# A change to a kernel

A Trainium2 kernel in raw Bass. Each change is traced through the code before it is run; then its result is given, and at the end why.

## The inputs

The reference program's inputs, by name, type and shape:

~~~text
L0_attn_x: float32 [32, 256, 128]
L0_attn_Wkqv: float32 [16, 128, 264]
L0_attn_bkqv: float32 [16, 264]
L0_attn_Wp: float32 [128, 128]
L0_attn_bp: float32 [128]
L0_ffn_gate_w: float32 [16, 128]
L0_ffn_e_bias: float32 [16]
L0_ffn_gate_proj: float32 [16, 64, 128]
L0_ffn_up_proj: float32 [16, 64, 128]
L0_ffn_down_proj: float32 [16, 128, 64]
L0_ffn_shared_gate_w: float32 [64, 128]
L0_ffn_shared_up_w: float32 [64, 128]
L0_ffn_shared_down_w: float32 [128, 64]
L1_attn_wq: float32 [128, 128]
L1_attn_wk: float32 [128, 128]
L1_attn_wv: float32 [128, 128]
L1_attn_wo: float32 [128, 128]
L1_ffn_w1: float32 [128, 512]
L1_ffn_b1: float32 [512]
L1_ffn_w2: float32 [512, 128]
L1_ffn_b2: float32 [128]
~~~

## The kernel

This version passes the check below. Parts that the changes do not touch are left out, as marked.

~~~python
from contextlib import ExitStack
import concourse.bass as bass
from concourse import mybir
ALU = mybir.AluOpType
ACT = mybir.ActivationFunctionType
F32 = mybir.dt.float32
BF16 = mybir.dt.bfloat16
F32R = mybir.dt.float32r
AX_X = mybir.AxisListType.X
P = 128
H = 16
DH = P // H
N = 256
TB = N // P
VW = DH + 1
LN_EPS = 1e-5
E = 16
# ... lines 18 to 25 left out
CHUNK = 512
TC = CHUNK // P
WIDTH = 512
WB = WIDTH // P
# ... lines 30 to 32 left out
C_IDENT, C_MASK, C_ZSUM, C_LAST, C_WIDTH = 0, P, 2 * P, 3 * P, 4 * P
R_BP, R_EB, R_B2, R_WIDTH = 0, P, P + E, 2 * P + E
ROWS = 32
def after(engine, semaphore, count):
    if isinstance(count, int) and count <= 0:
        return
    engine.wait_ge(semaphore, count)
# ... lines 40 to 43 left out
class Names:
    def __init__(self, nc, stack):
        self.nc, self.stack = nc, stack
    def sb(self, name, shape, dt=F32):
        return self.stack.enter_context(self.nc.sbuf_tensor(name, shape, dt))
    def ps(self, name, shape, dt=F32):
        return self.stack.enter_context(self.nc.psum_tensor(name, shape, dt))
    def sem(self, name):
        return self.stack.enter_context(self.nc.semaphore(name))
def load_and_fold(nc, io, keep, tiles):
    with ExitStack() as stack:
        m = Names(nc, stack)
# ... lines 56 to 62 stand in the diff
        gate_rows = m.sb("gate_rows", [P, PAIRS, P])
# ... lines 64 to 72 left out
        eps = m.sb("eps_attn", [P, 1])
        bank = [m.ps(f"prep{i}", [P, 512]) for i in range(8)]
        ident_in, consts_in = m.sem("ident_in"), m.sem("consts_in")
        small_in, late_in = m.sem("small_in"), m.sem("late_in")
# ... lines 77 to 82 left out
        stats_done, var_done, std_done, inverted = m.sem("stats_done0"), m.sem("var_done0"), m.sem("std_done0"), m.sem("inverted0")
        bank_full, read_by_dve, read_by_act = m.sem("bank_full"), m.sem("read_by_dve"), m.sem("read_by_act")
        jobs = []
        DVE_COPY, ACT_COPY, ROUND, FOLD = range(4)
        def job(kind, parts, cols, items, dst):
            jobs.append((kind, parts, cols, items, dst))
        def transposes(kind, sources, dst, parts=P):
            items = [(slice(P * i, P * i + s.shape[0]), s, None) for i, s in enumerate(sources)]
            cols = P * len(sources) if sources[0].shape[0] == P else sources[0].shape[0]
            job(kind, parts, cols, items, dst)
        zsum = consts[:, C_ZSUM:C_ZSUM + P]
# ... lines 94 to 101 left out
        turned = len(jobs)
# ... lines 103 to 105 left out
                (keep.fold_hi[:, 4 * g:4 * g + 4, :], keep.fold_lo[:, 4 * g:4 * g + 4, :]))
# ... lines 107 to 113 stand in the diff
                transposes(ROUND, [rows[:, j, :] for j in range(j0, j0 + 4)], tuple(t[:, j0:j0 + 4, :] for t in pair))
# ... lines 115 to 117 left out
        down = down_cols[:, 0:E, :].rearrange("p (j e) i -> p j (e i)", e=2)
# ... lines 119 to 126 left out
        with nc.Block() as block:
            @block.sync
            def _(sp):
# ... lines 130 to 132 left out
                sp.dma_start(wkqv[:, 0:4, :], w[:, 0:4, :]).then_inc(wkqv_in[0], 16)
                row = lambda name: io[name].rearrange("(a n) -> a n", a=1)
                for dst, src in (
                    (bq_rows[:, :], io["L0_attn_bkqv"][:, P:2 * P]),
                    (bv_row[:, :].rearrange("a (h e) -> a h e", h=H),
                     io["L0_attn_bkqv"][:, 2 * P:2 * P + DH].rearrange("(a h) e -> a h e", a=1)),
# ... lines 139 to 145 stand in the diff
                    sp.dma_start(wkqv[:, 4 * g:4 * g + 4, :], w[:, 4 * g:4 * g + 4, :]).then_inc(wkqv_in[g], 16)
# ... lines 147 to 149 left out
                sp.dma_start(shared_rows[0:INTER, :], io["L0_ffn_shared_gate_w"]).then_inc(gate_in, 16)
# ... lines 151 to 156 left out
                for dst, src in (
# ... lines 158 to 162 left out
                    (keep.wp[:, :], io["L0_attn_Wp"]),
# ... lines 164 to 170 stand in the diff
                nc.gpsimd.memset(ones_row[:, :], 1.0).then_inc(ones_set, 1)
                for g in range(H // 4):
                    flat = lambda part: part[:, 4 * g:4 * g + 4, :].rearrange("p a b -> p (a b)")
                    pool.wait_ge(read_by_act, by_act(turned + g))
# ... lines 175 to 180 left out
            def _(pe):
                pe.wait_ge(ident_in, 16)
                pe.wait_ge(consts_in, 16)
# ... lines 184 to 190 stand in the diff
                        pe.wait_ge(ones_set, 1)
# ... lines 192 to 244 left out
            def _(dve):
# ... lines 246 to 250 left out
                def aggregates(some):
                    dve.wait_ge(stats_done, some[-1] + 1)
                    for t in some:
                        v.bn_aggr(keep.mv[:, t, :], keep.stats[:, t, :]).then_inc(var_done, 1)
# ... lines 255 to 258 left out
                for n, (kind, parts, cols, items, dst) in enumerate(jobs):
# ... lines 260 to 266 stand in the diff
                    if kind in (ACT_COPY, FOLD):
# ... lines 268 to 290 left out
        std, eps = m.sb(f"std_{name}", [P, tiles]), m.sb(f"eps_{name}", [P, 1])
# ... lines 292 to 295 left out
            def _(act):
                act.wait_ge(eps_set, 1)
                nc.scalar.activation(std[:, :], keep.mv[:, :, 1], ACT.Sqrt, bias=eps[:, 0:1]).then_inc(std_done, 1)
            @block.vector
            def _(dve):
                nc.vector.memset(eps[:, :], LN_EPS).then_inc(eps_set, 1)
                dve.wait_ge(std_done, 1)
                nc.vector.reciprocal(keep.rstd[:, :], std[:, :]).then_inc(inverted, 1)
                dve.wait_ge(inverted, 1)
                nc.vector.scalar_tensor_tensor(out=keep.shift[:, :], in0=keep.mv[:, :, 0], scalar=-1.0,
                                               in1=keep.rstd[:, :], op0=ALU.mult, op1=ALU.mult)
def causal_attention(nc, keep, batches):
    pairs = batches // 2
    PT = 2 * TB
# ... lines 310 to 320 left out
        xh = m.sb("xh0", [P, PT, P])
        xTs = m.sb("xTs0", [P, W2])
# ... lines 323 to 336 left out
        part_stats = m.sb("part_stats0", [P, PT, 6])
        part_mv = m.sb("part_mv0", [P, PT, 2])
# ... lines 339 to 341 left out
        o_ps = m.ps("o_ps0", [P, 512])
        misc = m.ps("misc0", [P, 512])
        set_up, cleared, stats_done = m.sem("set_up"), m.sem("cleared"), m.sem("stats_done1")
        v_cleared, var_done, mv_kept = m.sem("v_cleared0"), m.sem("var_done1"), m.sem("mv_kept1")
        xh_done, xh_turned, xTs_done = m.sem("xh_done"), m.sem("xh_turned"), m.sem("xTs_done")
# ... lines 347 to 351 left out
        o_copied, o_turned, rec_done, attn_done = m.sem("o_copied"), m.sem("o_turned"), m.sem("rec_done"), m.sem("attn_done")
        attn_turned, attnT_done, proj_ready, res_done = m.sem("attn_turned"), m.sem("attnT_done"), m.sem("proj_ready"), m.sem("res_done")
# ... lines 354 to 435 left out
        def pe_turn_attn(pe, p):
            pe.wait_ge(attn_done, (p + 1) * PT)
            for t in range(PT):
                last = nc.tensor.transpose(misc[:, t * P:(t + 1) * P], attn[:, t, :], keep.ident)
            last.then_inc(attn_turned, 1)
        def pe_project(pe, p):
            pe.wait_ge(attnT_done, p + 1)
            for t in range(PT):
                last = nc.tensor.matmul(misc[:, t * P:(t + 1) * P], attnT[:, t * P:(t + 1) * P], keep.wp[:, :],
                                        start=True, stop=True)
            last.then_inc(proj_ready, 1)
# ... lines 447 to 470 left out
        def act_attnT(act, p):
            act.wait_ge(attn_turned, p + 1)
            after(act, proj_ready, p)
            nc.scalar.copy(attnT[:, :], misc[:, :]).then_inc(attnT_done, 1)
# ... lines 475 to 527 left out
        def dve_copy_o(dve, p, g):
            dve.wait_ge(pv_done, (p * GROUPS + g + 1) * 2)
            after(dve, o_turned, p * PT)
            nc.vector.tensor_copy(o[:, :, g, :], o_ps[:, :].rearrange("p (a n) -> p a n", a=2)).then_inc(o_copied, 1)
# ... lines 532 to 540 left out
        def dve_residual(dve, p):
            dve.wait_ge(proj_ready, p + 1)
            dve.wait_ge(bp_added, p + 1)
            xs = keep.x[:, bass.ds(p * PT, PT), :]
            nc.vector.tensor_tensor(xs, misc[:, :].rearrange("p (t d) -> p t d", t=PT), xs, ALU.add
                                    ).then_inc(res_done, 1)
        def dve_stats(p):
            for t in range(PT):
                nc.vector.bn_stats(part_stats[:, t, :], keep.x[:, p * PT + t, :]).then_inc(stats_done, 1)
        def dve_aggregate(p):
            for t in range(PT):
                nc.vector.bn_aggr(part_mv[:, t, :], part_stats[:, t, :]).then_inc(var_done, 1)
        def dve_keep_moments(p):
            nc.vector.tensor_copy(keep.mv[:, bass.ds(p * PT, PT), :], part_mv[:, :, :]).then_inc(mv_kept, 1)
        def over_turns(engine, body):
            turns = pairs // 2
            def turn(r, first, last):
                for i in range(2):
                    body(2 * r + i, i, first and i == 0, last and i == 1)
# ... lines 560 to 565 left out
        END = pairs - 1
# ... lines 567 to 699 left out
def over_pairs(engine, pairs, body):
    body(0, True)
    if pairs > 1:
        body(1, False)
    if pairs > 2:
        with engine.Fori(2, pairs) as p:
            body(p, False)
# ... lines 707 to 713 left out
def moe(nc, keep, tiles):
    chunks = tiles // TC
    pairs = chunks // 2
# ... lines 717 to 719 left out
    RING, LAG, PIECE, XRING = 3, 2, 2, 4
# ... lines 721 to 732 left out
    with ExitStack() as stack:
        m = Names(nc, stack)
        xh = m.sb("xh1", [P, 2, TC, P])
        xTs = m.sb("xTs1", [P, XRING, CHUNK])
# ... lines 737 to 762 left out
        part_stats = m.sb("part_stats1", [P, TC, 6])
        part_mv = m.sb("part_mv1", [P, TC, 2])
# ... lines 765 to 767 left out
        y_ps = m.ps("y_ps", [P, 512])
        xh_done, xh_turned, xTs_done = m.sem("xh_done1"), m.sem("xh_turned1"), m.sem("xTs_done1")
# ... lines 770 to 776 left out
        down_done, res_done, stats_done = m.sem("down_done"), m.sem("res_done2"), m.sem("stats_done2")
        var_done, ahead_done = m.sem("var_done2"), m.sem("ahead_done")
# ... lines 779 to 931 left out
        def dve_residual(dve, c):
            dve.wait_ge(down_done, (c + 1) * BLOCKS)
            xs = keep.x[:, c * TC:(c + 1) * TC, :]
            nc.vector.tensor_tensor(xs, y_ps[:, :].rearrange("p (t d) -> p t d", t=TC), xs, ALU.add).then_inc(res_done, 1)
        def dve_stats(dve, c):
            dve.wait_ge(res_done, c + 1)
            for t in range(TC):
                nc.vector.bn_stats(part_stats[:, t, :], keep.x[:, c * TC + t, :]).then_inc(stats_done, 1)
        def dve_aggregate(dve, c):
            dve.wait_ge(stats_done, (c + 1) * TC)
            for t in range(TC):
                nc.vector.bn_aggr(keep.mv[:, c * TC + t, :], part_stats[:, t, :]).then_inc(var_done, 1)
        with nc.Block() as block:
# ... lines 945 to 1043 left out
            def _(dve):
# ... lines 1045 to 1074 left out
                        dve_route(dve, of_pair, part)
# ... lines 1076 to 1082 stand in the diff
    PITCH = 64
# ... lines 1084 to 1089 left out
    TURN = 3
    PRODUCTS = (0, 1, 2, 3)
    ROWS_BY_SCALAR = (0, 3)
# ... lines 1093 to 1098 stand in the diff
        xTs = m.sb("xTs3", [P, N])
# ... lines 1100 to 1108 left out
        rec = m.sb("rec3", [P, TB, H])
# ... lines 1110 to 1117 stand in the diff
        r_ps = [m.ps(f"r_ps{n}", [P, 512]) for n in range(2)]
# ... lines 1119 to 1122 left out
        inverse = spread(256, 128, "p (a j s h) -> p a j s h", a=2, s=2, h=H)
# ... lines 1124 to 1130 stand in the diff
        sides_done, inverse_done, masked_done, far_done = S_("sides_done"), S_("inverse_done"), S_("masked_done"), S_("far_done")
        inv_hi_done, rows_done, rows_turned, rowsT_done = S_("inv_hi_done"), S_("rows_done"), S_("rows_turned"), [S_(f"rowsT_done{n}") for n in range(2)]
        pair_ready, dist_done, u_done = S_("pair_ready"), S_("dist_done"), S_("u_done")
        raised = S_("raised")
# ... lines 1135 to 1140 stand in the diff
            return (i * HP + p) % RING
# ... lines 1142 to 1145 left out
        def pe_turn_x(pe, b):
            pe.wait_ge(xh_done, (b + 1) * TB)
# ... lines 1148 to 1152 left out
            last.then_inc(xh_turned, 1)
        def pe_qkv(pe, b, j):
            pe.wait_ge(xT_done, b + 1)
# ... lines 1156 to 1158 left out
                             stop=True).then_inc(qkv_ready, 1)
# ... lines 1160 to 1165 stand in the diff
                    at = (side * TB + j) * P
# ... lines 1167 to 1169 left out
        def pe_pairs(pe, b, p, i):
            pe.wait_ge(rowsT_done[p % 2], b * (HP // 2) + p // 2 + 1)
# ... lines 1172 to 1182 left out
        def pe_values(pe, b, g, i):
            pe.wait_ge(w_done, b * HP + 2 * g + 2)
            if g == 0:
# ... lines 1186 to 1191 stand in the diff
                    at = q % 2 * W2 + j * N
# ... lines 1193 to 1196 left out
        def pe_turn_o(pe, b, j, i, users):
            pe.wait_ge(o_copied, (b + 1) * 2)
            pe.wait_ge(hi_done, users * TB)
            pe.wait_ge(qkv_taken, users * TB)
            after(pe, attn_done, b * TB + j)
            for g in range(GROUPS):
                last = nc.tensor.transpose(misc[:, g * P:(g + 1) * P], o[:, i, g, j * P:(j + 1) * P], keep.ident)
            last.then_inc(o_turned, 1)
        def pe_turn_attn(pe, b):
            pe.wait_ge(attn_done, (b + 1) * TB)
            for j in range(TB):
                last = nc.tensor.transpose(misc[:, j * P:(j + 1) * P], attn[:, j, :], keep.ident)
            last.then_inc(attn_turned, 1)
        def pe_project(pe, b):
            pe.wait_ge(attnT_done, b + 1)
            for j in range(TB):
# ... lines 1213 to 1218 stand in the diff
                t = b * TB + j
                nc.scalar.activation(xh[:, j, :], keep.x[:, t, :], ACT.Identity, bias=keep.shift_col(t),
                                     scale=keep.rstd_col(t)).then_inc(xh_done, 1)
        def act_xT(act, b):
            act.wait_ge(xh_turned, b + 1)
            after(act, qkv_ready, b * TB)
            nc.scalar.copy(xTs[:, :], misc[:, 0:N]).then_inc(xT_done, 1)
# ... lines 1226 to 1255 left out
        def act_weights(act, b, p, i, logarithm):
            pair = u[:, slot(i, p), :]
            whole = p in PRODUCTS
            if logarithm:
                act.wait_ge(sum_done, b * HP + p + 1)
                nc.scalar.activation(pair, pair, ACT.Ln, bias=1.0 if whole else 0.0).then_inc(ln_done, 1)
            else:
                act.wait_ge(ln_done, b * HP + p + 1)
                nc.scalar.activation(pair, pair, ACT.Exp, scale=-1.0 if whole else -2.0).then_inc(w_done, 1)
        def act_attnT(act, b):
# ... lines 1266 to 1271 stand in the diff
        def pool_product(pool, b, p, i):
            pool.wait_ge(u_done, b * HP + p + 1)
            before = spare_user(b, p)
# ... lines 1275 to 1338 left out
        def dve_copy_o(dve, b, n, i):
            dve.wait_ge(pv_done, b * GROUPS + 2 * n + 2)
            after(dve, o_turned, (b - TURN + 1) * TB)
            nc.vector.tensor_copy(o[:, i, 2 * n:2 * n + 2, :], o_ps[:, :].rearrange("p (g n) -> p g n", g=2)
                                  ).then_inc(o_copied, 1)
        def dve_normalise(dve, b, j):
# ... lines 1345 to 1352 left out
        def dve_residual(dve, b):
            dve.wait_ge(proj_ready, b + 1)
# ... lines 1355 to 1378 stand in the diff
        with nc.Block() as block:
            @block.tensor
            def _(pe):
# ... lines 1382 to 1384 left out
# ... lines 1385 to 1391 stand in the diff
                            pe_pairs(pe, *following, i if p + 1 < HP else (i + 1) % TURN)
# ... lines 1393 to 1405 left out
                        if two_before:
# ... lines 1407 to 1410 left out
                            if p == PROJECT_AT:
                                pe_project(pe, b - 2)
# ... lines 1413 to 1429 stand in the diff
# ... lines 1430 to 1432 left out
# ... lines 1433 to 1443 stand in the diff
                    if one_after:
                        act_xT(act, b + 1)
                    for p in range(0, HP, 2):
                        if one_before:
# ... lines 1448 to 1455 stand in the diff
                            act_attnT(act, b - 2)
                        if one_after and p == 4:
# ... lines 1458 to 1468 stand in the diff
# ... lines 1469 to 1471 left out
# ... lines 1472 to 1479 stand in the diff
                        pool_sum(pool, b, p, i)
                over_batches(pool, body)
            @block.vector
            def _(dve):
# ... lines 1484 to 1488 left out
# ... lines 1489 to 1519 stand in the diff
                            dve_normalise(dve, b - 2, p - BACK_AT - 1)
# ... lines 1521 to 1525 left out
                        following = next_pair(b, p, one_after)
# ... lines 1527 to 1662 stand in the diff
        self.mv = m.sb("mv", [P, tiles, 2])
# ... lines 1664 to 1666 left out
        self.ident_f = m.sb("ident", [P, P])
# ... lines 1668 to 1674 stand in the diff
# ... lines 1675 to 1683 left out
    def rstd_col(self, t):
        return self.rstd[:, bass.ds(t, 1)] if not isinstance(t, int) else self.rstd[:, t:t + 1]
def two_blocks(nc, io, out, batches, stop=9):
    tiles = batches * TB
    with ExitStack() as stack:
        keep = Kept(Names(nc, stack), tiles)
        with ExitStack() as first:
# ... lines 1691 to 1694 left out
            if stop >= 2:
                rstd_of_all(nc, keep, tiles, "moe")
# ... lines 1697 to 1706 stand in the diff
            @block.sync
            def _(sp):
                y = out.rearrange("b (j p) d -> p (b j) d", p=P)
                sp.dma_start(y, keep.x[:, :, :]).then_inc(stored, 16)
                sp.wait_ge(stored, 16)
# ... lines 1712 to 1734 left out
    io = {name: nc.dram_tensor(name, a.shape, mybir.dt.from_np(a.dtype), kind="ExternalInput").ap()
          for name, a in arrays.items()}
# ... lines 1737 to 1741 left out
~~~

## The check

Each version is built for the chip and then run in the instruction-level simulator with its race detector on. The run must end, and the outputs must be finite and agree with the reference within bounds. A version can fail by a data race, a semaphore race, a deadlock, NaN or inf, wrong values, a read of memory that it has not written, or a refusal by the build. The simulator fills memory that was never written with NaN and refuses most reads of bytes that still belong to an earlier tile.

## Change 1, to the kernel above

~~~diff
--- before.py
+++ after.py
@@ -56,7 +56,6 @@
         consts = m.sb("consts_sb", [P, C_WIDTH])
         wkqv = m.sb("wkqv", [P, H, 2 * P + DH])
         bq_rows = m.sb("bq_rows", [H, P])
-        b1_rows = m.sb("b1_rows", [WB, P])
         bias_row = m.sb("bias_row", [1, R_WIDTH])
         bv_row = m.sb("bv_row", [1, P])
         ones_row = m.sb("ones_row", [1, P])
@@ -107,7 +106,6 @@
         job(DVE_COPY, P, P, [(slice(0, P), zsum, wkqv[:, :, 2 * P:2 * P + DH]),
                              (slice(0, P), consts[0:1, C_LAST:C_LAST + P], bv_row[:, :])], keep.wv0[:, :])
         job(DVE_COPY, P, R_WIDTH, [(slice(0, R_WIDTH), ones_row[:, :], bias_row[:, :])], keep.biases[:, :])
-        transposes(DVE_COPY, [b1_rows[:, :]], keep.b1T[:, :])
         gates = len(jobs)
         for rows, pair in ((gate_rows, keep.gateT), (up_rows, keep.upT)):
             for j0 in (0, 4):
@@ -139,7 +137,6 @@
                     (bias_row[:, R_BP:R_BP + P], row("L0_attn_bp")),
                     (bias_row[:, R_EB:R_EB + E], row("L0_ffn_e_bias")),
                     (bias_row[:, R_B2:R_B2 + P], row("L1_ffn_b2")),
-                    (b1_rows[:, :], io["L1_ffn_b1"].rearrange("(w p) -> w p", p=P)),
                 ):
                     sp.dma_start(dst, src).then_inc(small_in, 16)
                 for g in range(1, H // 4):
@@ -164,7 +161,7 @@
                 ):
                     sp.dma_start(dst, src).then_inc(late_in, 16)
                 sp.wait_ge(late_in, 16 * 6)
-                sp.wait_ge(small_in, 16 * 6)
+                sp.wait_ge(small_in, 16 * 5)
             @block.gpsimd
             def _(pool):
                 nc.gpsimd.memset(eps[:, :], LN_EPS).then_inc(eps_set, 1)
@@ -184,7 +181,7 @@
                 for n, (kind, parts, cols, items, dst) in enumerate(jobs):
                     i = n % 8
                     if n == 0:
-                        pe.wait_ge(small_in, 16 * 6)
+                        pe.wait_ge(small_in, 16 * 5)
                     elif n < turned:
                         pe.wait_ge(wkqv_in[(n - 1) // 2], 16)
                     elif n == biased:
@@ -260,7 +257,7 @@
                     i = n % 8
                     if n == turned:
                         stats(range(0, tiles // 2))
-                    if n == turned + H // 4 + 3:
+                    if n == turned + H // 4 + 2:
                         stats(range(tiles // 2, tiles))
                         aggregates(range(0, tiles // 2))
                         aggregates(range(tiles // 2, tiles))
@@ -1076,7 +1073,7 @@
                 dve_residual(dve, chunks - 1)
                 dve_stats(dve, chunks - 1)
                 dve_aggregate(dve, chunks - 1)
-def hyperbolic_attention(nc, keep, batches):
+def hyperbolic_attention_and_mlp(nc, io, keep, y_dram, batches):
     GROUP = 4
     GROUPS = H // GROUP
     HP = H // 2
@@ -1093,6 +1090,8 @@
     EARLY_ROWS = 5
     VALUES_AT = (2, 3, 4, 5)
     BACK_AT, ATTN_AT, PROJECT_AT = 4, 6, 7
+    TURN_X4_AT, HIDDEN_AT = 2, 3
+    HW = WB // 2
     with ExitStack() as stack:
         m = Names(nc, stack)
         xh = m.sb("xh3", [P, TB, P])
@@ -1110,8 +1109,21 @@
         attn = m.sb("attn3", [P, TB, P])
         attnT = m.sb("attnT3", [P, N])
         twos = m.sb("twos", [P, 4])
-        part_stats = m.sb("part_stats3", [P, TB, 6])
-        part_mv = m.sb("part_mv3", [P, TB, 2])
+        part_stats = m.sb("part_stats3", [P, TURN, TB, 6])
+        part_mv = m.sb("part_mv3", [P, TURN, TB, 2])
+        eps = m.sb("eps4", [P, 1])
+        std4 = m.sb("std4", [P, TURN, TB])
+        rstd4 = m.sb("rstd4", [P, TURN, TB])
+        xh4 = m.sb("xh4", [P, TURN, TB, P])
+        xT4 = m.sb("xT4", [P, N])
+        hidden = m.sb("hidden", [P, WB, N])
+        w1_rows = m.sb("w1_rows", [P, WIDTH])
+        w1 = m.sb("w1", [P, WIDTH])
+        w2 = m.sb("w2", [P, WB, P])
+        b1_row = m.sb("b1_row", [1, WIDTH])
+        zsum = m.sb("zsum4", [P, P])
+        last_row = m.sb("last_row4", [1, P])
+        ones_row = m.sb("ones_row4", [1, P])
         d_ps = m.ps("d_ps", [P, 2 * W2])
         i_ps = m.ps("i_ps", [P, 2 * W2])
         o_ps = m.ps("o_ps3", [P, 512])
@@ -1124,7 +1136,7 @@
         far = spread(384, 64, "p (a j h) -> p a j h", a=2, h=H)
         S_ = m.sem
         zeroed, v_cleared, stats_done = S_("zeroed"), S_("v_cleared"), S_("stats_done3")
-        var_done, mv_kept = S_("var_done3"), S_("mv_kept3")
+        var_done = S_("var_done3")
         xh_done, xh_turned, xT_done, qkv_ready = S_("xh_done3"), S_("xh_turned3"), S_("xT_done3"), S_("qkv_ready")
         hi_done, qkv_taken = S_("hi_done"), S_("qkv_taken")
         norm2_done, split_done, gap_done = S_("norm2_done"), S_("split_done"), S_("gap_done")
@@ -1135,6 +1147,10 @@
         prod_done, root_done, sum_done, ln_done, w_done, pv_done = S_("prod_done"), S_("root_done"), S_("sum_done3"), S_("ln_done"), S_("w_done"), S_("pv_done3")
         o_copied, o_turned, rec_done, attn_done = S_("o_copied3"), S_("o_turned3"), S_("rec_done3"), S_("attn_done3")
         attn_turned, attnT_done, proj_ready, res_done = S_("attn_turned3"), S_("attnT_done3"), S_("proj_ready3"), S_("res_done3")
+        weights_in, w1_ready, w1_folded, rows_set = S_("weights_in4"), S_("w1_ready"), S_("w1_folded"), S_("rows_set4")
+        std4_done, rstd4_done, xh4_done, x4_turned = S_("std4_done"), S_("rstd4_done"), S_("xh4_done"), S_("x4_turned")
+        xT4_done, h_ready, relu_done = S_("xT4_done"), S_("h_ready"), S_("relu_done")
+        y_ready, y_done, y_stored = S_("y_ready"), S_("y_done"), S_("y_stored")
         def spare_user(b, p):
             return (b, p - SPARE) if p >= SPARE else (b - 1, p + SPARE if p + SPARE < HP else p)
         def slot(i, p):
@@ -1160,6 +1176,7 @@
         def pe_turn_rows(pe, b, p):
             if p == 0:
                 pe.wait_ge(rows_done, b + 1)
+                after(pe, relu_done, 2 * (b - 4))
             after(pe, rowsT_done[p % 2], b * (HP // 2) + p // 2)
             for side in range(2):
                 for j in range(TB):
@@ -1186,6 +1203,8 @@
                 pe.wait_ge(qkv_taken, (b + 1) * TB)
             if g % 2 == 0:
                 after(pe, o_copied, b * 2 + g // 2)
+            if g == 0:
+                after(pe, y_done, b - 3)
             for j in range(TB):
                 for q in range(GROUP):
                     out = o_ps[q * ROWS:(q + 1) * ROWS, (g % 2) * N:(g % 2 + 1) * N]
@@ -1213,6 +1232,41 @@
                 last = nc.tensor.matmul(misc[:, N + j * P:N + (j + 1) * P], attnT[:, j * P:(j + 1) * P],
                                         keep.qkvoT[:, 3, :], start=True, stop=True)
             last.then_inc(proj_ready, 1)
+        def pe_fold_w1(pe):
+            pe.wait_ge(weights_in, 16 * 5)
+            nc.tensor.matmul(o_ps[:, :], zsum[:, :], w1_rows[:, :], start=True, stop=False)
+            nc.tensor.matmul(o_ps[:, :], last_row[:, :], b1_row[:, :], start=False, stop=True).then_inc(w1_ready, 1)
+        def pe_turn_x4(pe, b, i, rows_read):
+            pe.wait_ge(xh4_done, (b + 1) * TB)
+            pe.wait_ge(rowsT_done[0], rows_read)
+            after(pe, relu_done, 2 * b)
+            for j in range(TB):
+                last = nc.tensor.transpose(r_ps[0][:, j * P:(j + 1) * P], xh4[:, i, j, :], keep.ident)
+            last.then_inc(x4_turned, 1)
+        def pe_hidden(pe, b, half, rows_read):
+            if half == 0:
+                pe.wait_ge(w1_folded, 1)
+            pe.wait_ge(xT4_done, b + 1)
+            if half == 0:
+                pe.wait_ge(rowsT_done[1], rows_read)
+                after(pe, relu_done, 2 * b - 1)
+            for n in range(HW):
+                w = half * HW + n
+                last = nc.tensor.matmul(r_ps[1 - half][:, n * N:(n + 1) * N], w1[:, w * P:(w + 1) * P], xT4[:, :], start=True,
+                                        stop=True)
+            last.then_inc(h_ready, 1)
+        def pe_y(pe, b, copies):
+            pe.wait_ge(o_copied, copies)
+            pe.wait_ge(relu_done, 2 * (b + 1))
+            after(pe, y_done, b)
+            for j in range(TB):
+                out = o_ps[:, N + j * P:N + (j + 1) * P]
+                nc.tensor.matmul(out, ones_row[:, :], keep.biases[0:1, R_B2:R_B2 + P], start=(j == 0), stop=False,
+                                 skip_group_check=True)
+                for w in range(WB):
+                    last = nc.tensor.matmul(out, hidden[:, w, j * P:(j + 1) * P], w2[:, w, :], start=False,
+                                            stop=(w == WB - 1), skip_group_check=True)
+            last.then_inc(y_ready, 1)
         def act_norm(act, b):
             after(act, xh_turned, b)
             for j in range(TB):
@@ -1266,6 +1320,22 @@
             act.wait_ge(attn_turned, b + 1)
             after(act, proj_ready, b)
             nc.scalar.copy(attnT[:, :], misc[:, 0:N]).then_inc(attnT_done, 1)
+        def act_fold_w1(act):
+            act.wait_ge(w1_ready, 1)
+            act.wait_ge(rows_set, 3)
+            nc.scalar.copy(w1[:, :], o_ps[:, :]).then_inc(w1_folded, 1)
+        def act_std4(act, b, i):
+            act.wait_ge(var_done, (b + 1) * TB)
+            nc.scalar.activation(std4[:, i, :], part_mv[:, i, :, 1], ACT.Sqrt, bias=eps[:, 0:1]).then_inc(std4_done, 1)
+        def act_xT4(act, b):
+            act.wait_ge(x4_turned, b + 1)
+            after(act, h_ready, 2 * b)
+            nc.scalar.copy(xT4[0:P - 1, :], r_ps[0][0:P - 1, 0:N]).then_inc(xT4_done, 1)
+        def act_relu(act, b, half):
+            act.wait_ge(h_ready, 2 * b + half + 1)
+            after(act, y_ready, b)
+            dst = hidden[:, half * HW:(half + 1) * HW, :].rearrange("p w n -> p (w n)")
+            nc.scalar.activation(dst, r_ps[1 - half][:, :], ACT.Relu).then_inc(relu_done, 1)
         def pool_sum(pool, b, p, i):
             pool.wait_ge(root_done, b * HP + p + 1)
             nc.gpsimd.tensor_tensor(u[:, slot(i, p), :], u[:, slot(i, p), :], spare[:, p % SPARE, :], ALU.add).then_inc(sum_done, 1)
@@ -1355,24 +1425,38 @@
             xs = keep.x[:, bass.ds(b * TB, TB), :]
             nc.vector.tensor_tensor(xs, misc[:, N:2 * N].rearrange("p (t d) -> p t d", t=TB), xs, ALU.add
                                     ).then_inc(res_done, 1)
-        def dve_stats(b):
+        def dve_stats(b, i):
             for j in range(TB):
-                nc.vector.bn_stats(part_stats[:, j, :], keep.x[:, b * TB + j, :]).then_inc(stats_done, 1)
-        def dve_aggregate(b):
+                nc.vector.bn_stats(part_stats[:, i, j, :], keep.x[:, b * TB + j, :]).then_inc(stats_done, 1)
+        def dve_aggregate(b, i):
             for j in range(TB):
-                nc.vector.bn_aggr(part_mv[:, j, :], part_stats[:, j, :]).then_inc(var_done, 1)
-        def dve_keep_moments(b):
-            nc.vector.tensor_copy(keep.mv[:, bass.ds(b * TB, TB), :], part_mv[:, :, :]).then_inc(mv_kept, 1)
+                nc.vector.bn_aggr(part_mv[:, i, j, :], part_stats[:, i, j, :]).then_inc(var_done, 1)
+        def dve_rstd4(dve, b, i):
+            dve.wait_ge(std4_done, b + 1)
+            nc.vector.reciprocal(rstd4[:, i, :], std4[:, i, :]).then_inc(rstd4_done, 1)
+        def dve_norm4(dve, b, i):
+            dve.wait_ge(rstd4_done, b + 1)
+            after(dve, x4_turned, b - TURN + 1)
+            for j in range(TB):
+                nc.vector.tensor_scalar(xh4[:, i, j, :], keep.x[:, b * TB + j, :], part_mv[:, i, j, 0:1], rstd4[:, i, j:j + 1],
+                                        ALU.subtract, ALU.mult).then_inc(xh4_done, 1)
+        def dve_y(dve, b):
+            dve.wait_ge(y_ready, b + 1)
+            xs = keep.x[:, bass.ds(b * TB, TB), :]
+            nc.vector.tensor_tensor(xs, o_ps[:, N:2 * N].rearrange("p (t d) -> p t d", t=TB), xs, ALU.add
+                                    ).then_inc(y_done, 1)
         def over_batches(engine, body):
             def turn(r, some):
                 for i in range(some):
                     b = TURN * r + i
                     known = isinstance(b, int)
-                    body(b, i, not known or b >= 1, not known or b >= 2, not known or b >= 3, not known or b + 1 < batches,
-                         not known or b + 2 < batches)
+                    before = lambda n: not known or b >= n
+                    behind = lambda n: not known or b + n < batches
+                    body(b, i, before(1), before(2), before(3), before(4), before(5), behind(1), behind(2))
             whole = batches // TURN
-            turn(0, TURN)
-            with engine.Fori(1, whole) as r:
+            for r in range(2):
+                turn(r, TURN)
+            with engine.Fori(2, whole) as r:
                 turn(r, TURN)
             turn(whole, batches % TURN)
         END = batches - 1
@@ -1385,7 +1469,8 @@
                 for p in range(EARLY_ROWS):
                     pe_turn_rows(pe, 0, p)
                 pe_pairs(pe, 0, 0, 0)
-                def body(b, i, one_before, two_before, three_before, one_after, two_after):
+                pe_fold_w1(pe)
+                def body(b, i, one_before, two_before, three_before, four_before, five_before, one_after, two_after):
                     for p in range(HP):
                         following = next_pair(b, p, one_after)
                         if following:
@@ -1413,17 +1498,46 @@
                         if one_after:
                             for r in {6: (2,), 7: (4,)}.get(p, ()):
                                 pe_turn_rows(pe, b + 1, r)
+                        if four_before and p == TURN_X4_AT:
+                            pe_turn_x4(pe, b - 4, (i - 4) % TURN, (b + 1) * (HP // 2))
+                        if four_before and p == HIDDEN_AT:
+                            for half in range(2):
+                                pe_hidden(pe, b - 4, half, (b + 1) * (HP // 2))
+                        if four_before and p == HP - 1:
+                            pe_y(pe, b - 4, 2 * b)
                 over_batches(pe, body)
-                def finish(b):
-                    after(pe, res_done, b)
-                    for j in range(TB):
-                        pe_turn_o(pe, b, j, b % TURN, batches)
-                    pe_turn_attn(pe, b)
-                    pe_project(pe, b)
-                finish(END - 1)
+                after(pe, res_done, END - 1)
+                def turn_o(b, j):
+                    pe_turn_o(pe, b, j, b % TURN, batches)
+                def hidden_of(b):
+                    for half in range(2):
+                        pe_hidden(pe, b, half, batches * (HP // 2))
+                def turn_x4(b):
+                    pe_turn_x4(pe, b, b % TURN, batches * (HP // 2))
+                copies = 2 * batches
+                for j in range(TB):
+                    turn_o(END - 1, j)
+                turn_x4(END - 3)
+                pe_turn_attn(pe, END - 1)
+                hidden_of(END - 3)
+                pe_project(pe, END - 1)
+                pe_y(pe, END - 3, copies - 2)
                 for g in range(GROUPS):
                     pe_values(pe, END, g, END % TURN)
-                finish(END)
+                after(pe, res_done, END)
+                turn_o(END, 0)
+                turn_x4(END - 2)
+                turn_o(END, 1)
+                pe_turn_attn(pe, END)
+                hidden_of(END - 2)
+                pe_project(pe, END)
+                turn_x4(END - 1)
+                pe_y(pe, END - 2, copies)
+                hidden_of(END - 1)
+                turn_x4(END)
+                pe_y(pe, END - 1, copies)
+                hidden_of(END)
+                pe_y(pe, END, copies)
             @block.scalar
             def _(act):
                 act_norm(act, 0)
@@ -1433,11 +1547,12 @@
                 for j in range(TB):
                     act_hi(act, 0, j)
                 copy_rows(act, 0, ROWS_BY_SCALAR[0], 0)
+                act_fold_w1(act)
                 def weights(b, i, p):
                     for logarithm in (True, False):
                         for n in range(2):
                             act_weights(act, b, p + n, i, logarithm)
-                def body(b, i, one_before, two_before, three_before, one_after, two_after):
+                def body(b, i, one_before, two_before, three_before, four_before, five_before, one_after, two_after):
                     copy_rows(act, b, ROWS_BY_SCALAR[1], i)
                     if one_before:
                         nc.scalar.preload_act_table_set("natural_log_exp_and_others")
@@ -1448,8 +1563,15 @@
                             weights(b - 1, (i - 1) % TURN, p)
                         if one_after and p in (0, 2):
                             act_hi(act, b + 1, p // 2)
+                        if four_before and p == 0:
+                            act_xT4(act, b - 4)
+                        if four_before and p == 2:
+                            for half in range(2):
+                                act_relu(act, b - 4, half)
                         if two_after and p == 4:
                             act_norm(act, b + 2)
+                    if three_before:
+                        act_std4(act, b - 3, i)
                     for p in range(HP):
                         act_roots(act, b, p, i)
                         if two_before and p == 5:
@@ -1458,11 +1580,27 @@
                             copy_rows(act, b + 1, ROWS_BY_SCALAR[0], (i + 1) % TURN)
                 over_batches(act, body)
                 nc.scalar.preload_act_table_set("natural_log_exp_and_others")
-                act_attnT(act, END - 1)
+                act_xT4(act, END - 3)
                 for p in range(0, HP, 2):
                     weights(END, END % TURN, p)
+                    if p == 0:
+                        for half in range(2):
+                            act_relu(act, END - 3, half)
+                        act_attnT(act, END - 1)
                 nc.scalar.preload_act_table_set("sqrt_and_others")
+                for b in (END - 2, END - 1):
+                    act_std4(act, b, b % TURN)
+                act_xT4(act, END - 2)
                 act_attnT(act, END)
+                for half in range(2):
+                    act_relu(act, END - 2, half)
+                act_xT4(act, END - 1)
+                for half in range(2):
+                    act_relu(act, END - 1, half)
+                act_std4(act, END, END % TURN)
+                act_xT4(act, END)
+                for half in range(2):
+                    act_relu(act, END, half)
             @block.gpsimd
             def _(pool):
                 nc.gpsimd.memset(rows[:, :, :, :, :].bitcast(F32), 0.0).then_inc(v_cleared, 1)
@@ -1472,8 +1610,11 @@
                 nc.gpsimd.memset(rows[:, 1, :, :, NORM_Q:NORM_Q + 2].bitcast(F32), 1.0).then_inc(zeroed, 1)
                 nc.gpsimd.memset(v[:, :, :, :, DH:VW], 1.0).then_inc(zeroed, 2)
                 nc.gpsimd.memset(twos[:, :], 2.0).then_inc(v_cleared, 1)
+                nc.gpsimd.memset(eps[:, :], LN_EPS).then_inc(rows_set, 1)
+                nc.gpsimd.memset(xT4[:, :], 1.0).then_inc(rows_set, 1)
+                nc.gpsimd.memset(ones_row[:, :], 1.0).then_inc(rows_set, 1)
                 pool.wait_ge(v_cleared, 3)
-                def body(b, i, one_before, two_before, three_before, one_after, two_after):
+                def body(b, i, one_before, two_before, three_before, four_before, five_before, one_after, two_after):
                     for p in PRODUCTS:
                         pool_product(pool, b, p, i)
                     for p in range(HP):
@@ -1489,31 +1630,34 @@
                 for p in (1, 2):
                     copy_rows(dve, 0, p, 0)
                 dve_distances(dve, 0, 0, 0)
-                def body(b, i, one_before, two_before, three_before, one_after, two_after):
+                def body(b, i, one_before, two_before, three_before, four_before, five_before, one_after, two_after):
                     for p in range(HP):
                         if p == 3 and three_before:
                             dve.wait_ge(res_done, b - 2)
                         if p == 4 and three_before:
                             dve.wait_ge(stats_done, (b - 2) * TB)
-                        if p == 5 and three_before:
-                            dve.wait_ge(var_done, (b - 2) * TB)
                         dve_ratio(dve, b, p, i)
                         if p == 0 and three_before:
                             dve_residual(dve, b - 3)
+                        if p == 0 and five_before:
+                            dve_y(dve, b - 5)
                         for r in {0: (4,), 1: (5, 6), 2: (7,)}.get(p, ()):
                             copy_rows(dve, b, r, i)
                         if p == 3 and three_before:
-                            dve_stats(b - 3)
+                            dve_stats(b - 3, i)
                         if p == 4 and three_before:
-                            dve_aggregate(b - 3)
+                            dve_aggregate(b - 3, i)
                         if p == 5 and three_before:
-                            dve_keep_moments(b - 3)
+                            dve_rstd4(dve, b - 3, i)
+                        if p == 6 and three_before:
+                            dve_norm4(dve, b - 3, i)
                         if one_before and p == 4:
                             dve_copy_o(dve, b - 1, 0, (i - 1) % TURN)
                         if one_after:
                             if p in (2, 4):
                                 dve_lo(dve, b + 1, p // 2 - 1, (i + 1) % TURN)
                             if p == 4:
+                                after(dve, relu_done, 2 * (b - 4) + 1)
                                 dve_features(dve, b + 1)
                                 dve_features_end(dve, b + 1)
                         if two_before and BACK_AT + 1 <= p < BACK_AT + 1 + TB:
@@ -1527,136 +1671,47 @@
                         if following:
                             dve_distances(dve, *following, i if p + 1 < HP else (i + 1) % TURN)
                 over_batches(dve, body)
+                last = lambda b: b % TURN
+                def dve_moments(b):
+                    dve.wait_ge(res_done, b + 1)
+                    dve_stats(b, last(b))
+                    dve.wait_ge(stats_done, (b + 1) * TB)
+                    dve_aggregate(b, last(b))
+                dve_y(dve, END - 4)
                 dve_residual(dve, END - 2)
-                dve.wait_ge(res_done, END - 1)
-                dve_stats(END - 2)
-                dve.wait_ge(stats_done, (END - 1) * TB)
-                dve_aggregate(END - 2)
-                dve.wait_ge(var_done, (END - 1) * TB)
-                dve_keep_moments(END - 2)
-                for b in (END - 1, END):
-                    if b == END:
-                        for n in range(2):
-                            dve_copy_o(dve, b, n, b % TURN)
-                    for j in range(TB):
-                        dve_normalise(dve, b, j)
-                    dve_residual(dve, b)
-                    dve.wait_ge(res_done, b + 1)
-                    dve_stats(b)
-                    dve.wait_ge(stats_done, (b + 1) * TB)
-                    dve_aggregate(b)
-                    dve.wait_ge(var_done, (b + 1) * TB)
-                    dve_keep_moments(b)
-def mlp(nc, io, keep, y_dram, tiles):
-    pairs = tiles // (2 * TC)
-    chunks = 2 * pairs
-    with ExitStack() as stack:
-        m = Names(nc, stack)
-        xh = m.sb("xh4", [P, 2, TC, P])
-        xTs = m.sb("xTs4", [P, 2, CHUNK])
-        hidden = m.sb("hidden", [P, 2, WB, CHUNK])
-        y = m.sb("y_rows", [P, 2, TC, P])
-        w1 = m.sb("w1", [P, WIDTH])
-        w2 = m.sb("w2", [P, WB, P])
-        x_ps = m.ps("x_ps4", [P, 512])
-        h_ps = [m.ps(f"h_ps{i}", [P, 512]) for i in range(4)]
-        y_ps = [m.ps(f"y_ps4{i}", [P, 512]) for i in range(2)]
-        xh_done, xh_turned, xT_done = m.sem("xh_done4"), m.sem("xh_turned4"), m.sem("xT_done4")
-        h_ready, relu_done = m.sem("h_ready"), m.sem("relu_done")
-        y_ready, bias_added, y_done = m.sem("y_ready"), m.sem("bias_added"), m.sem("y_done")
-        weights_in = m.sem("weights_in4")
-        stored = [m.sem(f"y_stored{i}") for i in range(2)]
-        with nc.Block() as block:
-            @block.tensor
-            def _(pe):
-                def turn(c, i):
-                    pe.wait_ge(xh_done, (c + 1) * TC)
-                    after(pe, xT_done, c)
-                    for t in range(TC):
-                        last = nc.tensor.transpose(x_ps[:, t * P:(t + 1) * P], xh[:, i, t, :], keep.ident)
-                    last.then_inc(xh_turned, 1)
-                def up(c, i, first):
-                    pe.wait_ge(xT_done, c + 1)
-                    for w in range(WB):
-                        if not (first and i == 0):
-                            pe.wait_ge(relu_done, (c - 1) * WB + w + 1)
-                        nc.tensor.matmul(h_ps[w][:, :], w1[:, w * P:(w + 1) * P], xTs[:, i, :], start=True,
-                                         stop=True).then_inc(h_ready, 1)
-                def down(c, i):
-                    after(pe, y_done, c - 1)
-                    for w in range(WB):
-                        pe.wait_ge(relu_done, c * WB + w + 1)
-                        for t in range(TC):
-                            last = nc.tensor.matmul(y_ps[i][:, t * P:(t + 1) * P], hidden[:, i, w, t * P:(t + 1) * P],
-                                                    w2[:, w, :], start=(w == 0 and t == 0),
-                                                    stop=(w == WB - 1), skip_group_check=True)
-                    last.then_inc(y_ready, 1)
-                pe.wait_ge(weights_in, 32)
-                def body(p, first):
-                    for i in range(2):
-                        c = 2 * p + i
-                        turn(c, i)
-                        if not (first and i == 0):
-                            down(c - 1, 1 - i)
-                        up(c, i, first)
-                over_pairs(pe, pairs, body)
-                down(chunks - 1, 1)
-            @block.scalar
-            def _(act):
-                def body(p, first):
-                    for i in range(2):
-                        c = 2 * p + i
-                        act.wait_ge(xh_turned, c + 1)
-                        if not first:
-                            act.wait_ge(h_ready, (c - 1) * WB)
-                        nc.scalar.copy(xTs[:, i, :], x_ps[:, :]).then_inc(xT_done, 1)
-                        for w in range(WB):
-                            act.wait_ge(h_ready, c * WB + w + 1)
-                            if not first:
-                                act.wait_ge(y_ready, c - 1)
-                            nc.scalar.activation(hidden[:, i, w, :], h_ps[w][:, :], ACT.Relu,
-                                                 bias=keep.b1T[:, w:w + 1]).then_inc(relu_done, 1)
-                over_pairs(act, pairs, body)
-            @block.vector
-            def _(dve):
-                b2 = keep.biases[:, R_B2:R_B2 + P].unsqueeze(1).to_broadcast([P, TC, P])
-                def norm(c, i):
-                    after(dve, xh_turned, c - 1)
-                    for t in range(TC):
-                        n = c * TC + t
-                        nc.vector.tensor_scalar(xh[:, i, t, :], keep.x[:, n, :], keep.mv[:, n, 0:1],
-                                                keep.rstd_col(n), ALU.subtract, ALU.mult).then_inc(xh_done, 1)
-                def finish(p, i, first):
-                    c = 2 * p + i
-                    if not first and not (isinstance(p, int) and p == 0):
-                        dve.wait_ge(stored[i], 16 * p)
-                    nc.vector.tensor_tensor(y[:, i, :, :], keep.x[:, bass.ds(c * TC, TC), :], b2,
-                                            ALU.add).then_inc(bias_added, 1)
-                    dve.wait_ge(bias_added, c + 1)
-                    dve.wait_ge(y_ready, c + 1)
-                    nc.vector.tensor_tensor(y[:, i, :, :], y_ps[i][:, :].rearrange("p (t d) -> p t d", t=TC),
-                                            y[:, i, :, :], ALU.add).then_inc(y_done, 1)
-                def body(p, first):
-                    norm(2 * p, 0)
-                    if not first:
-                        finish(p - 1, 1, False)
-                    norm(2 * p + 1, 1)
-                    finish(p, 0, first)
-                over_pairs(dve, pairs, body)
-                finish(pairs - 1, 1, pairs == 1)
+                dve_moments(END - 2)
+                for j in range(TB):
+                    dve_normalise(dve, END - 1, j)
+                dve_residual(dve, END - 1)
+                dve_moments(END - 1)
+                dve_y(dve, END - 3)
+                for n in range(2):
+                    dve_copy_o(dve, END, n, last(END))
+                for b in (END - 2, END - 1):
+                    dve_rstd4(dve, b, last(b))
+                    dve_norm4(dve, b, last(b))
+                for j in range(TB):
+                    dve_normalise(dve, END, j)
+                dve_residual(dve, END)
+                dve_moments(END)
+                dve_y(dve, END - 2)
+                dve_rstd4(dve, END, last(END))
+                dve_norm4(dve, END, last(END))
+                dve_y(dve, END - 1)
+                dve_y(dve, END)
             @block.sync
             def _(sp):
-                sp.dma_start(w1[:, :], io["L1_ffn_w1"]).then_inc(weights_in, 16)
+                row = lambda ap: ap.rearrange("(a n) -> a n", a=1)
+                sp.dma_start(w1_rows[:, :], io["L1_ffn_w1"]).then_inc(weights_in, 16)
+                sp.dma_start(zsum[:, :], io["consts"][:, C_ZSUM:C_ZSUM + P]).then_inc(weights_in, 16)
+                sp.dma_start(last_row[:, :], io["consts"][0:1, C_LAST:C_LAST + P]).then_inc(weights_in, 16)
+                sp.dma_start(b1_row[:, :], row(io["L1_ffn_b1"])).then_inc(weights_in, 16)
                 sp.dma_start(w2[:, :, :], io["L1_ffn_w2"].rearrange("(w p) d -> p w d", p=P)).then_inc(weights_in, 16)
-                dram = y_dram.rearrange("b (j p) d -> p (b j) d", p=P)
-                def body(p, first):
-                    for i in range(2):
-                        c = 2 * p + i
-                        sp.wait_ge(y_done, c + 1)
-                        sp.dma_start(dram[:, bass.ds(c * TC, TC), :], y[:, i, :, :]).then_inc(stored[i], 16)
-                over_pairs(sp, pairs, body)
-                for i in range(2):
-                    sp.wait_ge(stored[i], 16 * pairs)
+                y = y_dram.rearrange("b (j p) d -> p (b j) d", p=P)
+                for b in range(batches):
+                    sp.wait_ge(y_done, b + 1)
+                    sp.dma_start(y[:, b * TB:(b + 1) * TB, :], keep.x[:, b * TB:(b + 1) * TB, :]).then_inc(y_stored, 16)
+                sp.wait_ge(y_stored, 16 * batches)
 class Kept:
     def __init__(self, m, tiles):
         self.x = m.sb("x", [P, tiles, P])
@@ -1668,7 +1723,6 @@
         self.ident = self.ident_f[:, :]
         self.biases = m.sb("biases", [P, R_WIDTH])
         self.qkvoT = m.sb("qkvoT", [P, 4, P])
-        self.b1T = m.sb("b1T", [P, WB])
     def first_block(self, m):
         self.mask = m.sb("mask", [P, N])
         self.fold_hi = m.sb("fold_hi", [P, H, P], F32R)
@@ -1697,10 +1751,7 @@
                 moe(nc, keep, tiles)
         if stop >= 3:
             rstd_of_all(nc, keep, tiles, "hyp")
-            hyperbolic_attention(nc, keep, batches)
-        if stop >= 4:
-            rstd_of_all(nc, keep, tiles, "mlp")
-            mlp(nc, io, keep, out, tiles)
+            hyperbolic_attention_and_mlp(nc, io, keep, out, batches)
             return
         stored = stack.enter_context(nc.semaphore("stored"))
         with nc.Block() as block:
~~~

### Trace

1. Hunks in order.
- `b1_rows`, its transpose job, its DMA and `b1T` go; small_in target 96 becomes 80, and the second statistics job index drops by one.
- The function becomes `hyperbolic_attention_and_mlp`, adding `xh4`, `xT4`, `hidden`, `w1*`, `w2`, `b1_row`, `zsum`, `last_row`, `ones_row`, `eps`, `std4`, `rstd4`. Statistics get TURN slots.
- New semaphores: weights_in, w1_ready, w1_folded, rows_set, std4/rstd4/xh4/x4/xT4, h_ready, relu_done, y_ready, y_done, y_stored.
- `pe_turn_rows` gains a relu_done wait and `pe_values` a y_done wait.
- MLP work uses `r_ps[0]`, `r_ps[1]` and `o_ps`, shared with attention.
- The loop unrolls two turns and gains four/five_before. All tails are rewritten, `mlp` is removed, and sync stores `keep.x` batch by batch.

2. Does the small_in count agree? Six DMAs become five, and both waits read `16 * 5`. One job before `gates` is gone, so `H // 4 + 3` becomes `+ 2`. These agree.

3. Is the fold of w1 defined? PE waits `weights_in, 16 * 5`, and sync starts five DMAs. Matmul one is [128,128] by [128,512] into `o_ps`, one bank, start=True. Matmul two has K=1 and adds b1 through `last_row`. ACT then waits w1_ready and `rows_set, 3` (Pool: eps, xT4, ones_row) and copies. `act_xT4` writes partitions 0..126, so partition 127 of xT4 keeps 1.0 and meets the bias row. xh4 is mean-subtracted, which is what the zsum fold needs. Every operand has a writer before its reader. The first later writer of `o_ps` is `pe_values(0, 0)`, which waits w_done >= 2. ACT issues those Exp instructions after the copy, and the Trainium skill's PSUM page calls its queue strict FIFO.

4. PSUM space: d_ps and i_ps take two banks each (W2 is 2N by the indexing), o_ps and misc one each, and r_ps two, so eight as before. SBUF grows by roughly 18 KiB in this scope; the total cannot be formed from the printed lines.

5. Steady state of `r_ps`, body b=6. `pe_turn_x4(2)` at p=2 waits xh4_done 6, rowsT_done[0] 28 and relu_done 4. norm4(2) ran in body 5, so xh4_done reaches 6. Half 0 of `pe_hidden(2)` writes `r_ps[1]` after rowsT_done[1] 28 and relu_done 3, the count given by half 0 of batch 1. Half 1 overwrites `r_ps[0]` only after xT4_done 3, when ACT has read it. Row 0 of batch 7 waits `2 * (7 - 4)` = 6, meaning both relus of batch 2. xT4 is guarded by h_ready and hidden by y_ready.

6. Statistics slots: batch 3 in body 6 has i=0 and 3%3=0. `dve_rstd4` waits std4_done 4. ACT's std4 waits var_done 8, raised by aggregate at p=4, and DVE waits for std4 only at p=5. Could DVE at p=4 need this batch's roots through `spare`? The SPARE value is left out. The `else p` arm of `spare_user` has a use only if SPARE exceeds 4, in which case p=4 needs only an older user. No cycle is visible.

7. Accumulation in `pe_y`: j=0 starts with start=True, which by the skill's PSUM page clears has_written over the whole bank. j=1 begins with start=False on clear bits and overwrites, then adds. The values sharing this bank must already be copied, and `o_copied, copies` with copies=2b in body b covers batches 0..b-1. The sum is right.

8. Does steady-state `o_ps` reuse hold? In body 6, `pe_y(2)` runs at p=7. Body 7 runs `pe_values(6, 0)`, which waits y_done >= 6-3 = 3, so dve_y for 0, 1, 2 is finished. DVE does dve_y(2) in body 7 at p=0. The constant b-3 fits because the newest `pe_y` before `pe_values(b)` is that of b-4.

9. Does the same constant fit the tail? Take batches=32, END=31. Body 31 ends with `pe_y(27)`. The PE tail then runs turn_o(30), turn_x4(28), turn_attn(30), hidden_of(28), project(30), `pe_y(pe, END - 3, copies - 2)`, which is pe_y(28), and directly after it `pe_values(pe, END, g, ...)` for g=0..3. `pe_y(28)` waits o_copied 62, relu_done 58 and y_done 28. It leaves y in `o_ps[:, N:2N]`.

`pe_values(31, 0)` waits w_done >= 250, qkv_taken >= 64, o_copied >= 62 and y_done >= 28. y_done reaches 28 with dve_y(27); dve_y(28) would make it 29. So nothing here waits for the read of batch 28.

10. Could another edge close this? For g=1 the only extra wait is w_done >= 252. ACT raises that after relu(28) and attnT(30), neither of which follows dve_y(28). For g=2, o_copied >= 63 does come from `dve_copy_o(31, 0)`, placed after `dve_y(dve, END - 3)` on DVE, but g=0 and g=1 have gone by then. The DVE order is residual(30), moments(30), dve_y(28), and dve_y(28) starts only once `y_ready` >= 29, raised by the last matmul of pe_y(28). PE may therefore write columns 0:N (g=0) and N:2N (g=1) while, or before, DVE reads N:2N. The same bytes and the same bank are touched without order. On silicon the skill's PSUM page calls overlapping accesses in one bank and quadrant a collision.

11. Rest of the tail: pe_y(29) and later wait o_copied 64 and y_done counts equal to their own batch, so each waits for its predecessor's read. ACT runs relu(28) before attnT(30), which PE needs for project(30). DVE's rstd4(29) and (30) wait for ACT's std4 after all weights, which needs nothing from DVE beyond the moments already done. No cycle appears. The sync stores wait y_done b+1 and only the full y_stored total is read.

12. Weighing: the tail has one more `pe_y` before the last `pe_values` than the loop does, and `after(pe, y_done, b - 3)` is one short there. The missing order holds on every schedule and for any batch count, so a race detector should report PE's write to `o_ps` against dve_y(END-3)'s read. Wrong values could follow but would be met later. Hidden lines leave a small doubt about space or a cycle. The forecast is a data race in the tail.

Verdict before the run: it fails with a data race (chance of passing: 5 in 100).

### Result

The version failed with a data race.

~~~text
PsumBankConflict: PSUM bank conflict (core 0): DVE READ(o_ps3) and the earlier PE WRITE(o_ps3) both use PSUM bank 4, partitions 0-31, and nothing orders them: the earlier instruction is PE instruction #11662 and engine DVE is only synchronized with PE instructions through #11657.
Prior Instruction I-14755 :  PE Matmult out=[dt.float32@o_ps3_set:[[512, 32], [1, 256]]] in=[dt.float32@u_set+8448:[[12288, 128], [1, 256]], dt.float32@v3_set+1536:[[3072, 128], [1, 32]]] start_tensor_calc=False stop_tensor_calc=True tile_size=(128, 32) tile_position=(0, 0) 
Current Instruction I-18342 : DVE TensorTensor wait:S[y_ready]>=29 out=[dt.float32@x_set+7168:[[8192, 128], [1, 256]]] in=[dt.float32@o_ps3_set+256:[[512, 128], [1, 256]], dt.float32@x_set+7168:[[8192, 128], [1, 256]]] op=AluOpType.add  update:S[y_done]++1
~~~

## Trying a fix

Steps 9 and 10 found this. The DVE read waiting on y_ready>=29 at o_ps3_set+256 is dve_y(28); the PE Matmult on columns 0:256, #11662, belongs to pe_values(31, 0), beyond the #11657 that DVE is synchronized with. The last pe_values needs y_done 29.

~~~diff
--- before.py
+++ after.py
@@ -1523,4 +1523,5 @@
                 pe_project(pe, END - 1)
                 pe_y(pe, END - 3, copies - 2)
+                pe.wait_ge(y_done, END - 2)
                 for g in range(GROUPS):
                     pe_values(pe, END, g, END % TURN)
~~~

With END = 31 the new wait asks for y_done 29, which dve_y(28) raises, so its read ends before any pe_values(31) write. DVE places dve_y(28) before dve_copy_o(31, 0), and its earlier work needs only pe_project(30) and pe_y(28), so no cycle arises. The loop count b - 3 stays right. The later pe_y waits each name the preceding read. Some doubt remains over final values and left-out lines. Chance of passing: 88 in 100.

The patched version passed the check.

The pass confirms that waiting for `y_done` 29 orders the tail's read and writes, and that no deadlock follows; the patched version was not run on a chip. The patch cures the fault. The forecast's "needs only pe_project(30) and pe_y(28)" omits `dve_normalise(30)`, which likely needs `pe_turn_o(30)`, also earlier on PE. No other printed place needs mending.

## Why change 1 failed

A read of a PSUM bank by one engine has to be ordered against every write that another engine makes into the same quadrants of that bank, either before it or after it. Where a wait written as batch minus a constant is what puts the read before the next write, it has to name the newest unread result. Before the change `o_ps` carried only the value products, which `o_copied` guarded, and `mlp` had banks of its own.

A chip could return wrong values if the accesses overlap in time. The Trainium skill's PSUM page says that such an overlap in one bank and quadrant raises an error and mostly gives the reader wrong data, even at disjoint columns.

The trace in hindsight. The forecast was right. Steps 9 and 10 decided it: w_done 250, o_copied 62, qkv_taken 64 and y_done 28 recount correctly, and so does the needed 29. The assumed batches=32 is confirmed by the message's row of 8192 elements, 64 tiles of 128. Step 10's "The same bytes and the same bank are touched" holds through g=1; the reported pair is g=0, which shares only the bank. Step 6 rested on the left-out value of SPARE, and step 4 left the SBUF total open. The patched version differs from the failing one by one wait, so its pass settles both for the simulator: the build fits and no cycle appears.

To carry over. When a software-pipelined loop gets a hand-written tail that moves a producer ahead of another writer of the same PSUM bank, recount each wait written as batch minus a constant against the newest unread result in the tail. Disjoint columns of that bank do not excuse a missing wait.
